# A change to a kernel

A Trainium2 kernel in raw Bass. Each change is traced through the code before it is run; then its result is given, and at the end why.

## The inputs

From the reference program:

~~~python
kernel_name = 'mk_perceiver_d1_seqx_r2_68bc5c'
~~~

The reference program's inputs, by name, type and shape:

~~~text
x: float32 [8, 64, 512]
ctx_1024: float32 [8, 1601, 512]
L0_xattn_W: float32 [512, 512]
L0_xattn_b: float32 [512]
L0_attn_wq: float32 [512, 1024]
L0_attn_wk: float32 [512, 1024]
L0_attn_wv: float32 [512, 1024]
L0_attn_wo: float32 [1024, 512]
L0_attn_proj: float32 [64, 64]
L0_attn_w1: float32 [512, 2048]
L0_attn_b1: float32 [2048]
L0_attn_w2: float32 [2048, 512]
L0_attn_b2: float32 [512]
L0_attn_g1: float32 [512]
L0_attn_beta1: float32 [512]
L0_attn_g2: float32 [512]
L0_attn_beta2: float32 [512]
L0_ffn_w_router: float32 [512, 8]
L0_ffn_w0: float32 [8, 512, 1024]
L0_ffn_w1: float32 [8, 512, 1024]
L0_ffn_wo: float32 [8, 1024, 512]
~~~

## The kernel

This version passes the check below. Parts that the changes do not touch are left out, as marked.

~~~python
import concourse.bass as bass
from concourse import mybir
from contextlib import ExitStack
def perceiver_block(nc, ins, out):
    f32, f32r = mybir.dt.float32, mybir.dt.float32r
    ACT = mybir.ActivationFunctionType
    ALU = mybir.AluOpType
    AX = mybir.AxisListType
    P = 128
    B, S, D = ins["x"].shape
    KEYS = ins["ctx_1024"].shape[1]
    NT = B * S // P
    KD = D // P
    CH = 4
    FULL = KEYS // P
    NC = FULL // CH + 1
    REM = KEYS - FULL * P
    REMP = REM + REM % 2
    NKT = FULL + 1
    assert FULL % CH == 0 and REM > 0
    EPS = 1e-5
    H, DH = 16, 64
    HD = H * DH
    FF = ins["L0_attn_w1"].shape[1]
    E, _, FE = ins["L0_ffn_w0"].shape
    OV = 7
    NB = E + OV
    RING = 3
# ... lines 29 to 32 left out
    with ExitStack() as ctx:
        def sb(name, shape, dt=f32, scope=ctx):
            return scope.enter_context(nc.sbuf_tensor(name, shape, dt))
        def sem(name):
            return ctx.enter_context(nc.semaphore(name))
        bank = [ctx.enter_context(nc.psum_tensor(f"bank{i}", [P, 512], f32)) for i in range(8)]
# ... lines 39 to 93 left out
        zeros = sb("zeros", [P, D])
        ones = sb("ones", [P, P])
        before = sb("before", [P, P])
# ... lines 97 to 101 left out
        x1n = sb("x1n", [P, NT, D], f32, layer)
# ... lines 103 to 109 left out
        proj2 = sb("proj2", [P, P], f32, late)
# ... lines 111 to 117 left out
        v1 = sb("v1", [P, NT, H, DH + 1], f32, late)
        at = [sb(f"at{i}", [P, 4, P], f32, late) for i in range(2)]
        oT_hi = sb("oT_hi", [P, HD // P, P], f32r, late)
        oT_lo = sb("oT_lo", [P, HD // P, P], f32r, late)
# ... lines 122 to 165 left out
        xs = nc.dram_tensor("slots_x", [(NB + 1) * P, D], f32).ap()
        ys = nc.dram_tensor("slots_y", [NB * P, D], f32).ap()
# ... lines 168 to 172 left out
        var_ready, rstd_ready, pn_ready = sem("var_ready"), sem("rstd_ready"), sem("pn_ready")
# ... lines 174 to 186 left out
        avT_hi_ready, avT_lo_ready, xo_done, x1_ready = sem("avT_hi_ready"), sem("avT_lo_ready"), sem("xo_done"), sem("x1_ready")
        stored = sem("stored")
        zeros_ready, slots_zeroed, router_loaded, index_ready, order_ready = sem("zeros_ready"), sem("slots_zeroed"), sem("router_loaded"), sem("index_ready"), sem("order_ready")
# ... lines 190 to 205 left out
        vec_loaded, vec2_loaded = sem("vec_loaded"), sem("vec2_loaded")
        proj_loaded, proj_zero, proj_hi_ready, proj_lo_ready, mask_ready = sem("proj_loaded"), sem("proj_zero"), sem("proj_hi_ready"), sem("proj_lo_ready"), sem("mask_ready")
# ... lines 208 to 210 left out
        v_done, v_ready, v_one = sem("v_done"), sem("v_ready"), sem("v_one")
        a_done, a_ready, o_done, o_ready = sem("a_done"), sem("a_ready"), sem("o_done"), sem("o_ready")
        oT_done, oT_hi_ready, oT_lo_ready = sem("oT_done"), sem("oT_hi_ready"), sem("oT_lo_ready")
        ao_done, xa_ready = sem("ao_done"), sem("xa_ready")
        up_done, gelu_ready, gl_hi_ready, gl_lo_ready, dn_done, x2_ready = sem("up_done"), sem("gelu_ready"), sem("gl_hi_ready"), sem("gl_lo_ready"), sem("dn_done"), sem("x2_ready")
        def unit(name, half, rows=False):
            w = ins[name].rearrange("(k p) n -> p k n", p=P)
            return w[:, KD * half:KD * (half + 1), :] if rows else w[:, :, 512 * half:512 * (half + 1)]
        UNITS = [unit(f"L0_attn_{n}", half) for n in ("wq", "wk", "wv") for half in range(2)]
# ... lines 220 to 222 left out
        NU = len(UNITS)
        USED = [(z_done, 4 * (u + 1)) for u in range(4)] + [(v_done, NT), (v_done, 2 * NT), (ao_done, NT), (ao_done, NT)]
        for i in range(FF // 512):
            USED += [(up_done, 4 * (i + 1)), (dn_done, 4 * (i + 1))]
        def upper(u):
            return w_hi_ready[u % RING], u // RING + 1
        def lower(u):
            return w_lo_ready[u % RING], u // RING + 1
        EU = 6
        POOL_UNITS = (4, 5)
        def expert_unit(e, j):
            w = ins["L0_ffn_" + ("w0", "w1", "w0", "w1", "wo", "wo")[j]]
            w = w[bass.ds(e, 1), :, :].rearrange("o (k p) n -> p (o k) n", p=P)
            return w[:, KD * (j - 4):KD * (j - 3), :] if j >= 4 else w[:, :, 512 * (j // 2):512 * (j // 2 + 1)]
        def turn_of(e, j):
            before = len(range(j, NU, RING)) if j < RING else 0
            return before + e + 1
        def expert_blocks(engine, e):
            most = NB - 1 if isinstance(e, int) else NB - 2
            return [engine.value_load(blocks[0:1, i, bass.ds(e, 1)], min_val=0, max_val=most) for i in range(2)]
        TB = [bank[0], bank[1], bank[2]]
        SB = [bank[3], bank[4]]
        PB = [bank[5], bank[6]]
        VB = bank[7]
        G = FULL + 1
        LO_STEPS = (2, 1, 1, 1)
        PT_SPLIT = [(0, 8), (8, NKT)]
        def groups(c):
            if c < NC - 1:
                return [(CH * c + k, [k]) for k in range(KD)]
            return [(G - 1, list(range(KD)))]
        def width(c):
            return CH * P if c < NC - 1 else REM
        def t_bank(g):
            return TB[g % len(TB)]
        def t_before(b, g):
            if g >= len(TB):
                return G * b + g - len(TB) + 1
            if isinstance(b, int) and b == 0:
                return None
            last = max(h for h in range(G) if h % len(TB) == g)
            return G * (b - 1) + last + 1
        block = ctx.enter_context(nc.Block())
        @block.sync
        def _(sp):
            sp.dma_start(xt[:, :, :], x_v).then_inc(x_loaded, 16)
            sp.dma_start(Wn[:, :, :], ins["L0_xattn_W"].rearrange("(k p) h -> p k h", p=P)).then_inc(W_loaded, 16)
            with nc.allow_non_contiguous_dma(reason="512 bias values, once"):
                sp.dma_start(b_col[:, :], ins["L0_xattn_b"].rearrange("(k p) -> p k", p=P)).then_inc(b_loaded, 16)
            def load_ctx(b, c):
                src = ins["ctx_1024"][b]
                if c < NC - 1:
                    src = src[0:FULL * P, :].rearrange("(p j) d -> p j d", j=FULL)[:, CH * c:CH * (c + 1), :]
                    dst = raw[b % 2][:, CH * c:CH * (c + 1), :]
                else:
                    src, dst = src[FULL * P:KEYS, :], raw[b % 2][0:REM, FULL, :]
                sp.dma_start(dst, src).then_inc(ctx_loaded[b % 2][c], 16)
# ... lines 280 to 290 left out
            sp.dma_start(b_bc[:, :], ins["L0_xattn_b"].partition_broadcast(P)).then_inc(b_loaded, 16)
            sp.wait_ge(x1_ready, NT)
            for name, dst in (("g1", gain), ("beta1", shift), ("b2", b2_bc)):
                sp.dma_start(dst[:, :], ins[f"L0_attn_{name}"].partition_broadcast(P)).then_inc(vec_loaded, 16)
            for u in range(NU):
                if u == 8:
                    sp.wait_ge(xT_lo_ready, KD)
                    for name, dst in (("g2", gain), ("beta2", shift)):
                        sp.dma_start(dst[:, :], ins[f"L0_attn_{name}"].partition_broadcast(P)).then_inc(vec2_loaded, 16)
                if u >= RING:
                    sp.wait_ge(*lower(u - RING))
                sp.dma_start(w_raw[u % RING][:, :, :], UNITS[u]).then_inc(w_loaded[u % RING], 16)
                if u == 0:
                    with nc.allow_non_contiguous_dma(reason="bias values by partition, once"):
                        sp.dma_start(b1_col[:, :], ins["L0_attn_b1"].rearrange("(f p) -> p f", p=P)).then_inc(b1_loaded, 16)
                    sp.wait_ge(proj_zero, 1)
                    for s in range(2):
                        sp.dma_start(proj2[DH * s:DH * (s + 1), DH * s:DH * (s + 1)], ins["L0_attn_proj"]).then_inc(proj_loaded, 16)
            sp.dma_start(w_router[:, :, :], ins["L0_ffn_w_router"].rearrange("(k p) e -> p k e", p=P)).then_inc(router_loaded, 16)
            sp.wait_ge(zeros_ready, 1)
            sp.dma_start(xs.rearrange("(n p) d -> p n d", p=P), zeros[:, :].unsqueeze(1).to_broadcast([P, NB + 1, D])).then_inc(slots_zeroed, 16)
            sp.dma_start(ys[E * P:NB * P, :].rearrange("(n p) d -> p n d", p=P), zeros[:, :].unsqueeze(1).to_broadcast([P, OV, D])).then_inc(slots_zeroed, 16)
            def load_expert(e):
                for j in range(EU):
                    if not (isinstance(e, int) and j >= RING):
                        sp.wait_ge(e_lo_ready[j], turn_of(e, j) - 1)
                    sp.dma_start(e_raw[j][:, :, :], expert_unit(e, j)).then_inc(e_loaded[j], 16)
                    if isinstance(e, int) and j == RING - 1:
                        sp.wait_ge(x2_ready, NT)
# ... lines 320 to 322 left out
            sp.wait_ge(xo_ready, NT)
            sp.dma_start(out_v, xt[:, :, :]).then_inc(stored, 16)
            sp.wait_ge(stored, 16)
        @block.gpsimd
        def _(pool):
            steps = [0]
            def link(ins_):
                steps[0] += 1
                ins_.then_inc(pool_step, 1)
                pool.wait_ge(pool_step, steps[0])
# ... lines 333 to 336 left out
            pool.wait_ge(var_ready, 1)
            nc.gpsimd.tensor_tensor(rstd[:, :], rstd[:, :], mhalf[:, :], ALU.pow).then_inc(rstd_ready, 1)
            def take_pw(b, par):
                if not (isinstance(b, int) and b < 2):
                    pool.wait_ge(qk_done, NC * (b - 1))
                nc.gpsimd.tensor_copy(pw[par][:, :, :], pw_all[:, :, bass.ds(b, 1), :].rearrange("p k o m -> p k (o m)").bitcast(f32))\
                    .then_inc(pw_ready, 1)
            def split_ctx(b, par, c):
                first, last = CH * c, min(CH * (c + 1), NKT)
                pool.wait_ge(nat_hi_ready, NKT * b + last)
                nc.gpsimd.tensor_tensor(nat_lo[:, first:last, :], raw[par][:, first:last, :],
                                        nat_hi[:, first:last, :].bitcast(f32), ALU.subtract).then_inc(nat_lo_ready[c], 1)
            def stage(b, par, queries=True, following=True):
                split_ctx(b, par, 2)
                split_ctx(b, par, 3)
                if queries:
                    take_pw(b + 2, par)
                if following:
                    split_ctx(b + 1, 1 - par, 1)
# ... lines 356 to 361 left out
            with pool.Fori(0, B // 2 - 2) as i:
                stage(2 * i + 1, 1)
                stage(2 * i + 2, 0)
            stage(B - 3, 1)
            stage(B - 2, 0, queries=False)
            stage(B - 1, 1, queries=False, following=False)
            def root(count, t):
                pool.wait_ge(var_ready, count)
                nc.gpsimd.tensor_tensor(rstd[:, t:t + 1], rstd[:, t:t + 1], mhalf[:, t:t + 1], ALU.pow).then_inc(rstd_ready, 1)
            for t in range(NT):
                root(2 * t + 2, t)
                root(2 * t + 3, t)
            pool.wait_ge(x1_ready, NT)
            link(nc.gpsimd.memset(mask[:, :], 1.0))
            link(nc.gpsimd.affine_select(out=mask[:, :], in_=mask[:, :], compare_op=ALU.is_ge, fill=0.0, base=0,
                                         pattern=[[1, P]], channel_multiplier=-1))
            nc.gpsimd.affine_select(out=mask[:, S:P], in_=mask[:, S:P], compare_op=ALU.is_ge, fill=0.0, base=-S,
                                    pattern=[[0, P - S]], channel_multiplier=1).then_inc(mask_ready, 1)
            nc.gpsimd.iota(e_int[:, :], pattern=[[1, E]], base=0, channel_multiplier=0).then_inc(index_ready, 1)
            link(nc.gpsimd.memset(ones[:, :], 1.0))
            nc.gpsimd.affine_select(out=before[:, :], in_=ones[:, :], compare_op=ALU.is_gt, fill=0.0, base=0,
# ... lines 383 to 387 left out
            pool.wait_ge(var_ready, 3 * NT + 2)
            nc.gpsimd.tensor_tensor(rstd[:, :], rstd[:, :], mhalf[:, :], ALU.pow).then_inc(rstd_ready, 1)
            def split_w(e, j):
                pool.wait_ge(e_hi_ready[j], turn_of(e, j))
                nc.gpsimd.tensor_tensor(e_lo[j][:, :, :], e_raw[j][:, :, :], e_hi[j][:, :, :].bitcast(f32),
                                        ALU.subtract).then_inc(e_lo_ready[j], 1)
# ... lines 394 to 410 left out
        def _(act):
# ... lines 412 to 436 left out
            def low_scores(b, c):
                act.wait_ge(qk_done, NC * b + c + 1)
                if not (isinstance(b, int) and b == 0 and c < 2):
                    act.wait_ge(s_ready, NC * b + c - 1)
                nc.scalar.activation(sc_low[c % 2][:, 0:width(c)], SB[c % 2][S:2 * S, 0:width(c)], ACT.Copy).then_inc(s_low, 1)
            def take_av(b):
                act.wait_ge(avt_done, b + 1)
                nc.scalar.activation(avT[:, :, bass.ds(S * b, S)], VB[:, 0:KD * S].rearrange("p (k s) -> p k s", k=KD),
                                     ACT.Copy).then_inc(avt_ready, 1)
            def prob_parts(b):
                for h, (t0, t1) in enumerate(PT_SPLIT):
                    act.wait_ge(pt_done, 2 * b + h + 1)
                    if not (isinstance(b, int) and b == 0):
                        act.wait_ge(pv_done, NC * b)
                    nc.scalar.activation(pT[:, t0:t1, 0:S], PB[h][:, 0:(t1 - t0) * S].rearrange("p (j s) -> p j s", s=S),
                                         ACT.Copy).then_inc(pt_hi, 1)
            def exps(b, par):
                act.wait_ge(max_ready, b + 1)
                if not (isinstance(b, int) and b < 2):
                    act.wait_ge(rinv_ready, b - 1)
                nc.scalar.activation(sc[par][0:S, 0:KEYS], sc[par][0:S, 0:KEYS], ACT.Exp, bias=nbias[par][:, :],
                                     accum_out=rsum[par][:, :]).then_inc(exp_done, 1)
            def split_tiles(b, par, tiles):
                for j in tiles:
                    if j % CH == 0:
                        c = j // CH
                        act.wait_ge(ctx_loaded[par][c], 16 * (b // 2 + 1) if isinstance(b, int) else 16 * ((b - par) // 2 + 1))
                        if not (isinstance(b, int) and b == 0):
                            act.wait_ge(pv_done, NC * (b - 1) + c + 1)
                    nc.scalar.activation(nat_hi[:, j, :], raw[par][:, j, :], ACT.Copy).then_inc(nat_hi_ready, 1)
            def take_low_values(b):
                act.wait_ge(pv_done, NC * (b + 1))
                nc.scalar.activation(pv_low[:, :], VB[S:2 * S, :], ACT.Copy).then_inc(pv_low_ready, 1)
            def scale_values(b):
                act.wait_ge(rinv_ready, b + 1)
                act.wait_ge(av_sum, b + 1)
                nc.scalar.activation(av[0:S, :], pv_low[:, :], ACT.Copy, scale=rinv[:, :]).then_inc(av_ready, 1)
            def stage(b, par, scores=True, values=True, earlier=True, ahead=True):
                n, npar = b + 1, 1 - par
                def tiles(*js):
                    if values:
                        split_tiles(b, par, js)
# ... lines 479 to 528 left out
            nc.scalar.activation(avT_hi[:, :, :], avT[:, :, :], ACT.Copy).then_inc(avT_hi_ready, 1)
            def split_w(u):
                act.wait_ge(w_loaded[u % RING], 16 * (u // RING + 1))
                if u >= RING:
                    act.wait_ge(*USED[u - RING])
                nc.scalar.activation(w_hi[u % RING][:, :, :], w_raw[u % RING][:, :, :], ACT.Copy).then_inc(w_hi_ready[u % RING], 1)
            def upper_xT(n):
                for k in range(KD):
                    act.wait_ge(xT_done, KD * n + k + 1)
                    nc.scalar.activation(xT_hi[:, k, :], bank[k][:, :], ACT.Copy).then_inc(xT_hi_ready, 1)
            act.wait_ge(proj_loaded, 32)
            nc.scalar.activation(proj2_hi[:, :], proj2[:, :], ACT.Copy).then_inc(proj_hi_ready, 1)
            split_w(0)
            upper_xT(0)
            split_w(1)
            split_w(2)
            def upper_z(n):
                act.wait_ge(z_done, n + 1)
                if n >= 2:
                    act.wait_ge(f_done, n - 1)
                nc.scalar.activation(z_hi[n % 2][:, :], bank[n % 2][:, :], ACT.Copy).then_inc(z_hi_ready, 1)
            def exp_neg(n):
                act.wait_ge(neg_ready, n + 1)
                nc.scalar.activation(neg[n % 2][:, :], neg[n % 2][:, :], ACT.Exp).then_inc(e_ready, 1)
# ... lines 553 to 566 left out
            for t in range(NT):
                for half in range(2):
                    act.wait_ge(oT_done, 2 * t + half + 1)
                    if t >= 1:
                        act.wait_ge(ao_done, t)
                    nc.scalar.activation(oT_hi[:, 4 * half:4 * (half + 1), :], bank[4 + half][:, :].rearrange("p (k n) -> p k n", n=P),
                                         ACT.Copy).then_inc(oT_hi_ready, 1)
# ... lines 574 to 588 left out
            def split_e(e, j, wait):
                act.wait_ge(e_loaded[j], 16 * turn_of(e, j))
                act.wait_ge(*wait)
                nc.scalar.activation(e_hi[j][:, :, :], e_raw[j][:, :, :], ACT.Copy).then_inc(e_hi_ready[j], 1)
# ... lines 593 to 601 left out
            def load_rows(b):
                nc.scalar.dma_start(xg[:, :], xs[bass.ds(b * P, P), :]).then_inc(xg_loaded, 16)
            def upper_rows(b):
                act.wait_ge(xgT_done, b + 1)
                nc.scalar.activation(xgT_hi[:, :, :], bank[7][:, :].rearrange("p (k n) -> p k n", n=P), ACT.Copy).then_inc(xgT_hi_ready, 1)
            def silu(b, half):
                act.wait_ge(unit_done[2 * half], b + 1)
                nc.scalar.activation(sg[half][:, :], bank[2 * half][:, :], ACT.Silu).then_inc(silu_ready, 1)
            def upper_hidden(b, half):
                act.wait_ge(hmT_done, 2 * b + half + 1)
                nc.scalar.activation(hmT_hi[half][:, :, :], bank[4 + half][:, :].rearrange("p (k n) -> p k n", n=P),
                                     ACT.Copy).then_inc(hmT_hi_ready, 1)
            def expert_block(b, e, again=False, last=False):
                def split(j):
                    if not again and not last:
                        split_e(e + 1, j, (unit_done[j], b + 1))
# ... lines 618 to 633 left out
                act.wait_ge(y_ready, b + 2)
                nc.scalar.dma_start(ys[bass.ds(b * P, P), :], yb[:, :]).then_inc(last_y_stored if last else y_stored, 16)
            act.wait_ge(slots_ready, 4)
            act.wait_ge(scattered, 16 * 2 * NT)
# ... lines 638 to 652 left out
        def _(dve):
            steps = [0]
            def link(ins_):
                steps[0] += 1
                ins_.then_inc(dve_step, 1)
                dve.wait_ge(dve_step, steps[0])
# ... lines 659 to 667 left out
            link(last)
            nc.vector.tensor_scalar(rstd[:, :], mv[:, :, 1], EPS, None, ALU.add).then_inc(var_ready, 1)
            dve.wait_ge(rstd_ready, 1)
            for t in range(NT):
                nc.vector.tensor_scalar(pn[:, t, :], xt[:, t, :], mv[:, t, 0:1], rstd[:, t:t + 1],
# ... lines 673 to 683 left out
            def evacuate(b, c, between=()):
                for (g, ks), after in zip(groups(c), tuple(between) + (None,) * KD):
                    dve.wait_ge(t_hi, G * b + g + 1)
                    n = width(c) if len(ks) == 1 else REMP
                    nc.vector.tensor_tensor(ct_lo[c % 2][:, ks[0]:ks[-1] + 1, 0:n],
                                            t_bank(g)[:, :].rearrange("p (k n) -> p k n", k=len(ks))[:, :, 0:n],
                                            ct_hi[c % 2][:, ks[0]:ks[-1] + 1, 0:n].bitcast(f32), ALU.subtract).then_inc(t_lo, 1)
                    if after:
                        after()
            def add_scores(b, par, c):
                dve.wait_ge(s_low, NC * b + c + 1)
                if c == 0 and not (isinstance(b, int) and b < 2):
                    dve.wait_ge(pt_done, 2 * (b - 1))
                nc.vector.tensor_tensor(sc[par][0:S, 512 * c:512 * c + width(c)], SB[c % 2][0:S, 0:width(c)],
                                        sc_low[c % 2][:, 0:width(c)], ALU.add).then_inc(s_ready, 1)
            def chunk_max(b, par, c):
                dve.wait_ge(s_ready, NC * b + c + 1)
                return nc.vector.reduce_max(mx4[:, c:c + 1], sc[par][0:S, 512 * c:512 * c + width(c)], AX.X)
            def split_half(b, par, half):
                first, last = CH // 2 * half, CH // 2 * (half + 1)
                dve.wait_ge(nat_hi_ready, NKT * b + last)
                nc.vector.tensor_tensor(nat_lo[:, first:last, :], raw[par][:, first:last, :],
                                        nat_hi[:, first:last, :].bitcast(f32), ALU.subtract).then_inc(nat_lo_ready[0], 1)
            def step_to(ins_, n):
                ins_.then_inc(dve_step, 1)
                dve.wait_ge(dve_step, n)
            base = steps[0]
            def max_stage(b, par):
                n = base + 3 * b
                step_to(chunk_max(b, par, 3), n + 1)
                step_to(nc.vector.reduce_max(mx[:, 0:1], mx4[:, :], AX.X), n + 2)
                step_to(nc.vector.tensor_tensor(mx[:, 1:2], mx[:, 0:1], pb[:, bass.ds(b, 1)], ALU.add), n + 3)
                if not (isinstance(b, int) and b < 2):
                    dve.wait_ge(exp_done, b - 1)
                nc.vector.tensor_tensor(nbias[par][:, :], pb[:, bass.ds(b, 1)], mx[:, 1:2], ALU.subtract).then_inc(max_ready, 1)
            def prob_parts(b):
                for h, (t0, t1) in enumerate(PT_SPLIT):
                    dve.wait_ge(pt_hi, 2 * b + h + 1)
                    nc.vector.tensor_tensor(pT[:, t0:t1, S:2 * S], PB[h][:, 0:(t1 - t0) * S].rearrange("p (j s) -> p j s", s=S),
                                            pT[:, t0:t1, 0:S].bitcast(f32), ALU.subtract).then_inc(pt_lo, 1)
            def sum_values(b):
                dve.wait_ge(pv_low_ready, b + 1)
                nc.vector.tensor_tensor(pv_low[:, :], VB[0:S, :], pv_low[:, :], ALU.add).then_inc(av_sum, 1)
            def stage(b, par, scores=True, values=True, earlier=True, ahead=True):
                n, npar = b + 1, 1 - par
                if earlier:
# ... lines 730 to 772 left out
            def residual(t):
                dve.wait_ge(xo_done, t + 1)
                link(nc.vector.tensor_tensor(xo[:, t, :], bank[t][:, :], b_bc[:, :], ALU.add))
                nc.vector.scalar_tensor_tensor(xt[:, t, :], xo[:, t, :], 0.0, xt[:, t, :], ALU.max, ALU.add).then_inc(x1_ready, 1)
            def tile_stats(src, t):
                link(nc.vector.bn_stats(stats[:, t, :], src[:, t, :]))
                link(nc.vector.bn_aggr(mv[:, t, :], stats[:, t, :]))
                nc.vector.tensor_scalar(rstd[:, t:t + 1], mv[:, t, 1:2], EPS, None, ALU.add).then_inc(var_ready, 1)
            def normalise(dst, src, t):
                return nc.vector.tensor_scalar(dst[:, t, :], src[:, t, :], mv[:, t, 0:1], rstd[:, t:t + 1], ALU.subtract, ALU.mult)
            def gained(src, t, count):
                dve.wait_ge(rstd_ready, count)
                link(nc.vector.scalar_tensor_tensor(xn[:, t, :], src[:, t, :], mv[:, t, 0:1], gain[:, :], ALU.subtract, ALU.mult))
                nc.vector.scalar_tensor_tensor(xn[:, t, :], xn[:, t, :], rstd[:, t:t + 1], shift[:, :], ALU.mult, ALU.add).then_inc(xn_ready, 1)
            for t in range(NT):
                residual(t)
                if t == NT - 1:
                    dve.wait_ge(x1_ready, NT)
                    nc.vector.memset(zeros[:, :], 0.0).then_inc(zeros_ready, 1)
                    nc.vector.memset(proj2[:, :], 0.0).then_inc(proj_zero, 1)
                    nc.vector.memset(v1[:, :, :, DH:DH + 1], 1.0).then_inc(v_one, 1)
                dve.wait_ge(x1_ready, t + 1)
            for t in range(NT):
                tile_stats(xt, t)
                if t >= 1:
                    gained(x1n, t - 1, 2 * t + 1)
                dve.wait_ge(rstd_ready, 2 * t + 2)
                link(normalise(x1n, xt, t))
                tile_stats(x1n, t)
                if t == 0:
                    dve.wait_ge(vec_loaded, 48)
            gained(x1n, NT - 1, 2 * NT + 1)
            def split_w(u):
                dve.wait_ge(*upper(u))
                if u >= RING:
                    dve.wait_ge(*USED[u - RING])
                nc.vector.tensor_tensor(w_lo[u % RING][:, :, :], w_raw[u % RING][:, :, :], w_hi[u % RING][:, :, :].bitcast(f32),
                                        ALU.subtract).then_inc(w_lo_ready[u % RING], 1)
            def lower_xT(n):
                for k in range(KD):
                    dve.wait_ge(xT_hi_ready, KD * n + k + 1)
                    nc.vector.tensor_tensor(xT_lo[:, k, :], bank[k][:, :], xT_hi[:, k, :].bitcast(f32), ALU.subtract).then_inc(xT_lo_ready, 1)
            dve.wait_ge(proj_hi_ready, 1)
            nc.vector.tensor_tensor(proj2_lo[:, :], proj2[:, :], proj2_hi[:, :].bitcast(f32), ALU.subtract).then_inc(proj_lo_ready, 1)
            split_w(0)
            lower_xT(0)
            split_w(1)
            split_w(2)
            def lower_z(n):
                dve.wait_ge(z_hi_ready, n + 1)
                nc.vector.tensor_tensor(z_lo[n % 2][:, :], bank[n % 2][:, :], z_hi[n % 2][:, :].bitcast(f32), ALU.subtract).then_inc(z_lo_ready, 1)
            def negative(n):
                dve.wait_ge(f_done, n + 1)
                nc.vector.tensor_scalar(neg[n % 2][:, :], bank[2 + n % 2][:, :], 0.0, None, ALU.min).then_inc(neg_ready, 1)
            def feature(n):
                dve.wait_ge(e_ready, n + 1)
                nc.vector.scalar_tensor_tensor(phi[n // 8][:, n % 8, :], bank[2 + n % 2][:, :], 0.0, neg[n % 2][:, :],
                                               ALU.max, ALU.add).then_inc(phi_ready, 1)
            for n in range(H):
                lower_z(n)
# ... lines 833 to 840 left out
            for u in range(2):
                dve.wait_ge(v_ready, NT * (u + 1))
                split_w(6 + u)
            dve.wait_ge(mask_ready, 1)
            NG = 4 * NT
            def masked(n):
                dve.wait_ge(a_done, n + 1)
                if n >= 2:
                    dve.wait_ge(o_done, n - 1)
                nc.vector.tensor_tensor(at[n % 2][:, :, :], bank[n % 4][:, :].rearrange("p (h q) -> p h q", h=4),
                                        mask[:, :].unsqueeze(1).to_broadcast([P, 4, P]), ALU.mult).then_inc(a_ready, 1)
            def divided(n):
                t, g, s = n // 4, n // 2 % 2, n % 2
                o = bank[6 + n % 2][:, 0:4 * (DH + 1)].rearrange("p (h d) -> p h d", d=DH + 1)
                dve.wait_ge(o_done, n + 1)
                link(nc.vector.tensor_scalar(den[:, 0, :], o[:, :, DH], 1e-6, None, ALU.add))
                link(nc.vector.reciprocal(den[:, 1, :], den[:, 0, :]))
                if n % 4 == 0 and t >= 2:
                    dve.wait_ge(oT_done, 2 * (t - 1))
                dst = heads[:, t % 2, :].rearrange("p (m s d) -> p m s d", s=2, d=DH)[:, 4 * g:4 * (g + 1), s, :]
                nc.vector.tensor_tensor(dst, o[:, :, 0:DH], den[:, 1, :].unsqueeze(2).to_broadcast([P, 4, DH]), ALU.mult).then_inc(o_ready, 1)
            def lower_oT(t):
                for half in range(2):
                    dve.wait_ge(oT_hi_ready, 2 * t + half + 1)
                    nc.vector.tensor_tensor(oT_lo[:, 4 * half:4 * (half + 1), :], bank[4 + half][:, :].rearrange("p (k n) -> p k n", n=P),
                                            oT_hi[:, 4 * half:4 * (half + 1), :].bitcast(f32), ALU.subtract).then_inc(oT_lo_ready, 1)
            def attended(t):
                dve.wait_ge(ao_done, t + 1)
                nc.vector.tensor_tensor(x1n[:, t, :], x1n[:, t, :], bank[6 + t % 2][:, :], ALU.add).then_inc(xa_ready, 1)
            for t in range(NT):
                for n in range(4 * t, 4 * t + 4):
                    masked(n)
                    if n % 4 >= 1:
                        divided(n - 1)
                divided(4 * t + 3)
                lower_oT(t)
                if t == 0:
                    split_w(8)
                if t == NT - 1:
                    dve.wait_ge(oT_done, 2 * NT)
                    gained(x1n, 2, 2 * NT + 4)
                attended(t)
                dve.wait_ge(xa_ready, t + 1)
                tile_stats(x1n, t)
                if t == NT - 2:
                    dve.wait_ge(vec2_loaded, 32)
                    dve.wait_ge(oT_done, 2 * (NT - 1))
                    gained(x1n, 0, 2 * NT + 2)
                    gained(x1n, 1, 2 * NT + 3)
            gained(x1n, NT - 1, 2 * NT + 5)
            lower_xT(1)
            split_w(9)
            split_w(10)
            for n in range(FF // P):
                dve.wait_ge(gelu_ready, n + 1)
                if n >= 2:
                    dve.wait_ge(dn_done, n - 1)
                nc.vector.tensor_copy(gl_hi[n % 2][:, :], gl[n % 2][:, :]).then_inc(gl_hi_ready, 1)
# ... lines 899 to 911 left out
            for t in range(NT):
                nc.vector.tensor_tensor(xt[:, t, :], xt[:, t, :], bank[4 + t][:, :], ALU.add).then_inc(x2_ready, 1)
            dve.wait_ge(x2_ready, NT)
            for t in range(NT):
# ... lines 916 to 919 left out
            link(last)
            nc.vector.tensor_scalar(rstd[:, :], mv[:, :, 1], EPS, None, ALU.add).then_inc(var_ready, 1)
            dve.wait_ge(rstd_ready, 3 * NT + 2)
            for t in range(NT):
                normalise(xn, xt, t).then_inc(xn_ready, 1)
            dve.wait_ge(index_ready, 1)
            link(nc.vector.tensor_copy(e_idx[:, :], e_int[:, :]))
# ... lines 927 to 929 left out
            def over_tokens(a):
                return a.unsqueeze(1).to_broadcast([P, NT, E])
            def over_experts(a):
                return a.unsqueeze(2).to_broadcast([P, NT, E])
            def split_e(e, j):
                if j not in POOL_UNITS:
                    dve.wait_ge(e_hi_ready[j], turn_of(e, j))
                    nc.vector.tensor_tensor(e_lo[j][:, :, :], e_raw[j][:, :, :], e_hi[j][:, :, :].bitcast(f32),
                                            ALU.subtract).then_inc(e_lo_ready[j], 1)
# ... lines 939 to 942 left out
            for k in range(2):
# ... lines 944 to 948 left out
                if k == 0:
                    link(nc.vector.scalar_tensor_tensor(logits[:, :, :], pick[0][:, :, :], -3e38, logits[:, :, :], ALU.mult, ALU.add))
            nc.vector.tensor_tensor(chosen[:, :, :], pick[0][:, :, :], pick[1][:, :, :], ALU.add).then_inc(chosen_ready, 1)
            nc.vector.tensor_tensor(gap[:, :], best[1][:, :], best[0][:, :], ALU.subtract).then_inc(gap_ready, 1)
            split_e(0, 3)
# ... lines 954 to 975 left out
            def lower_rows(b):
                dve.wait_ge(xgT_hi_ready, b + 1)
                nc.vector.tensor_tensor(xgT_lo[:, :, :], bank[7][:, :].rearrange("p (k n) -> p k n", n=P), xgT_hi[:, :, :].bitcast(f32),
                                        ALU.subtract).then_inc(xgT_lo_ready, 1)
            def hidden(b, half):
                dve.wait_ge(silu_ready, 2 * b + half + 1)
                dve.wait_ge(unit_done[2 * half + 1], b + 1)
                nc.vector.tensor_tensor(hm[half][:, :], bank[2 * half + 1][:, :], sg[half][:, :], ALU.mult).then_inc(hm_ready, 1)
            def lower_hidden(b, half):
                dve.wait_ge(hmT_hi_ready, 2 * b + half + 1)
                nc.vector.tensor_tensor(hmT_lo[half][:, :, :], bank[4 + half][:, :].rearrange("p (k n) -> p k n", n=P),
                                        hmT_hi[half][:, :, :].bitcast(f32), ALU.subtract).then_inc(hmT_lo_ready, 1)
            def expert_block(b, e, again=False, last=False):
                def split(j):
                    if not again and not last:
                        split_e(e + 1, j)
# ... lines 992 to 1022 left out
        def _(pe):
            def product(dst, left, right, first=True, last=True):
                n = len(left)
                for k, ((lh, ll), (rh, rl)) in enumerate(zip(left, right)):
                    nc.tensor.matmul(dst, lh, rh, start=first and k == 0, stop=False)
                    nc.tensor.matmul(dst, lh, rl, start=False, stop=False)
                    mm = nc.tensor.matmul(dst, ll, rh, start=False, stop=last and k == n - 1)
                return mm
            def turn(dst, src, waited):
                if waited:
                    return nc.tensor.matmul(dst, src, ident[0:S, 0:S], start=True, stop=True)
                return nc.tensor.transpose(dst, src, ident[0:S, 0:S])
# ... lines 1035 to 1052 left out
            pe.wait_ge(pb_ready, 1)
            def transposes(b, par, c, some=slice(None)):
                pe.wait_ge(ctx_loaded[par][c], 16 * (b // 2 + 1) if isinstance(b, int) else 16 * ((b - par) // 2 + 1))
                tiles = range(CH * c, min(CH * (c + 1), NKT))
                for g, ks in groups(c)[some]:
# ... lines 1058 to 1067 left out
            def scores(b, par, c):
                g_last = groups(c)[-1][0]
                pe.wait_ge(t_lo, G * b + g_last + 1)
                if c >= 2:
                    pe.wait_ge(s_ready, NC * b + c - 1)
                elif not (isinstance(b, int) and b == 0):
                    pe.wait_ge(s_ready, NC * (b - 1) + NC - 2 + c + 1)
                n = width(c) if c < NC - 1 else REMP
                for k in range(KD):
                    nc.tensor.matmul(SB[c % 2][:, 0:n], pw[par][:, k, :], ct_hi[c % 2][:, k, 0:n], start=k == 0, stop=False)
                    mm = nc.tensor.matmul(SB[c % 2][:, 0:n], pw[par][:, k, :], ct_lo[c % 2][:, k, 0:n], start=False, stop=k == KD - 1)
                mm.then_inc(qk_done, 1)
            def av_transposes(b):
                pe.wait_ge(av_ready, b + 1)
                for k in range(KD):
                    mm = turn(VB[:, k * S:(k + 1) * S], av[:, k * P:(k + 1) * P], k == 0)
                mm.then_inc(avt_done, 1)
            def prob_transposes(b, par):
                pe.wait_ge(exp_done, b + 1)
                for h, (t0, t1) in enumerate(PT_SPLIT):
                    if not (isinstance(b, int) and b == 0):
                        pe.wait_ge(pt_lo, 2 * (b - 1) + h + 1)
                    for j in range(t0, t1):
                        mm = turn(PB[h][:, (j - t0) * S:(j - t0 + 1) * S], sc[par][:, j * P:(j + 1) * P], j == t0)
                    mm.then_inc(pt_done, 1)
            def values_of(b, c):
                if c == 0 and not (isinstance(b, int) and b == 0):
                    pe.wait_ge(avt_ready, b)
                for h, (t0, t1) in enumerate(PT_SPLIT):
                    if CH * c == t0:
                        pe.wait_ge(pt_lo, 2 * b + h + 1)
                pe.wait_ge(nat_lo_ready[c], LO_STEPS[c] * (b + 1))
                for j in range(CH * c, min(CH * (c + 1), NKT)):
                    nc.tensor.matmul(VB[:, :], pT[:, j, :], nat_hi[:, j, :], start=j == 0, stop=False)
                    mm = nc.tensor.matmul(VB[:, :], pT[:, j, :], nat_lo[:, j, :], start=False, stop=j == NKT - 1)
                mm.then_inc(pv_done, 1)
            def stage(b, par, scores_too=True, values=True, earlier=True, ahead=True):
                n, npar = b + 1, 1 - par
                if values:
# ... lines 1107 to 1153 left out
            def parts(u):
                return w_hi[u % RING], w_lo[u % RING]
            def transpose_xn(n):
                for t in range(NT):
                    pe.wait_ge(xn_ready, NT * n + t + 1)
                    for k in range(KD):
                        mm = nc.tensor.transpose(bank[k][:, t * P:(t + 1) * P], xn[:, t, k * P:(k + 1) * P], ident[:, :])
                        if t == NT - 1:
                            mm.then_inc(xT_done, 1)
                pe.wait_ge(xT_lo_ready, KD * (n + 1))
            xT = [(xT_hi[:, k, :], xT_lo[:, k, :]) for k in range(KD)]
            def columns(u, m):
                hi, lo = parts(u)
                return [(hi[:, k, m * P:(m + 1) * P], lo[:, k, m * P:(m + 1) * P]) for k in range(KD)]
            def rows(u):
                hi, lo = parts(u)
                return [(hi[:, k, :], lo[:, k, :]) for k in range(KD)]
            pe.wait_ge(x1_ready, NT)
            transpose_xn(0)
            def features(n):
                pe.wait_ge(z_lo_ready, n + 1)
                if n >= 2:
                    pe.wait_ge(phi_ready, n - 1)
                product(bank[2 + n % 2][:, :], [(proj2_hi[:, :], proj2_lo[:, :])], [(z_hi[n % 2][:, :], z_lo[n % 2][:, :])]).then_inc(f_done, 1)
            pe.wait_ge(proj_lo_ready, 1)
            for n in range(H):
                u = n // 4
                if n % 4 == 0:
                    pe.wait_ge(*lower(u))
                if n >= 2:
                    pe.wait_ge(z_lo_ready, n - 1)
                product(bank[n % 2][:, :], columns(u, n % 4), xT).then_inc(z_done, 1)
                if n >= 1:
                    features(n - 1)
            features(H - 1)
            for u in range(2):
                pe.wait_ge(*lower(4 + u))
                for t in range(NT):
                    n = NT * u + t
                    if n >= 2:
                        pe.wait_ge(v_ready, n - 1)
                    product(bank[4 + n % 2][:, :], [(hi[:, t * P:(t + 1) * P], lo[:, t * P:(t + 1) * P]) for hi, lo in xT],
                            rows(4 + u)).then_inc(v_done, 1)
            pe.wait_ge(v_ready, 2 * NT)
            pe.wait_ge(v_one, 1)
            pe.wait_ge(phi_ready, H)
            def weights(n):
                t, g, s = n // 4, n // 2 % 2, n % 2
                if n >= 4:
                    pe.wait_ge(a_ready, n - 3)
                half = slice(DH * s, DH * (s + 1))
                for m in range(4):
                    k, q = (phi[i][half, 4 * g + m, t * P:(t + 1) * P] for i in (1, 0))
                    mm = nc.tensor.matmul(bank[n % 4][:, m * P:(m + 1) * P], k, q, start=True, stop=True)
                mm.then_inc(a_done, 1)
            def weighted(n):
                t, g, s = n // 4, n // 2 % 2, n % 2
                pe.wait_ge(a_ready, n + 1)
                if n >= 2:
                    pe.wait_ge(o_ready, n - 1)
                if t and n % 4 < 2:
                    pe.wait_ge(xa_ready, t)
                for m in range(4):
                    head = 2 * (4 * g + m) + s
                    mm = nc.tensor.matmul(bank[6 + n % 2][:, m * (DH + 1):(m + 1) * (DH + 1)], at[n % 2][:, m, :], v1[:, t, head, :],
                                          start=True, stop=True)
                mm.then_inc(o_done, 1)
            for t in range(NT):
                for n in range(4 * t, 4 * t + 4):
                    weights(n)
                    if n % 4 >= 1:
                        weighted(n - 1)
                weighted(4 * t + 3)
                pe.wait_ge(o_ready, 4 * t + 4)
                for half in range(2):
                    if t >= 1:
                        pe.wait_ge(oT_lo_ready, 2 * t - 1 + half)
                    for k in range(4):
                        at_ = (4 * half + k) * P
                        mm = nc.tensor.transpose(bank[4 + half][:, k * P:(k + 1) * P], heads[:, t % 2, at_:at_ + P], ident[:, :])
                    mm.then_inc(oT_done, 1)
                pe.wait_ge(oT_lo_ready, 2 * t + 2)
                pe.wait_ge(*lower(6))
                pe.wait_ge(*lower(7))
                product(bank[6 + t % 2][:, :], [(oT_hi[:, k, :], oT_lo[:, k, :]) for k in range(HD // P)],
                        rows(6) + rows(7)).then_inc(ao_done, 1)
            transpose_xn(1)
            def down(n):
                if n % 4 == 0:
                    pe.wait_ge(*lower(9 + 2 * (n // 4)))
                hi, lo = parts(9 + 2 * (n // 4))
                pe.wait_ge(gl_lo_ready, n + 1)
                for t in range(NT):
                    left = (gl_hi[n % 2][:, t * P:(t + 1) * P], gl_lo[n % 2][:, t * P:(t + 1) * P])
                    mm = product(bank[4 + t][:, :], [left], [(hi[:, n % 4, :], lo[:, n % 4, :])], n == 0, n == FF // P - 1)
                mm.then_inc(dn_done, 1)
            for n in range(FF // P):
                u = 8 + 2 * (n // 4)
                if n % 4 == 0:
                    pe.wait_ge(*lower(u))
                if n >= 2:
                    pe.wait_ge(gelu_ready, n - 1)
                product(bank[n % 2][:, :], columns(u, n % 4), xT).then_inc(up_done, 1)
                if n >= 1:
                    down(n - 1)
# ... lines 1259 to 1279 left out
            def rows_transposed(b):
                pe.wait_ge(xg_loaded, 16 * (b + 1))
                for k in range(KD):
                    mm = nc.tensor.transpose(bank[7][:, k * P:(k + 1) * P], xg[:, k * P:(k + 1) * P], ident[:, :])
                mm.then_inc(xgT_done, 1)
            def unit_rows(j):
                return [(e_hi[j][:, k, :], e_lo[j][:, k, :]) for k in range(KD)]
            def up(e, j):
                pe.wait_ge(e_lo_ready[j], turn_of(e, j))
                product(bank[j][:, :], [(xgT_hi[:, k, :], xgT_lo[:, k, :]) for k in range(KD)], unit_rows(j)).then_inc(unit_done[j], 1)
            def hidden_transposed(b, half):
                pe.wait_ge(hm_ready, 2 * b + half + 1)
                for k in range(4):
                    mm = nc.tensor.transpose(bank[4 + half][:, k * P:(k + 1) * P], hm[half][:, k * P:(k + 1) * P], ident[:, :])
                mm.then_inc(hmT_done, 1)
            def down_half(b, e, half):
                pe.wait_ge(e_lo_ready[4 + half], turn_of(e, 4 + half))
                pe.wait_ge(hmT_lo_ready, 2 * b + half + 1)
                product(bank[6][:, :], [(hmT_hi[half][:, k, :], hmT_lo[half][:, k, :]) for k in range(4)], unit_rows(4 + half),
                        half == 0, half == 1).then_inc(unit_done[4 + half], 1)
# ... lines 1300 to 1328 left out
def kernel(**inputs):
# ... lines 1330 to 1335 left out
    for name in inputs:
        a = _np.ascontiguousarray(inputs[name])
        arrays[f"in_{name}_dram"] = a
        args[name] = nc.dram_tensor(f"in_{name}_dram", a.shape, _mybir.dt.from_np(a.dtype), kind="ExternalInput").ap()
    out = nc.dram_tensor("out_0_dram", inputs["x"].shape, _mybir.dt.float32, kind="ExternalOutput").ap()
# ... lines 1341 to 1344 left out
~~~

## The check

Each version is built for the chip and then run in the instruction-level simulator with its race detector on. The run must end, and the outputs must be finite and agree with the reference within bounds. A version can fail by a data race, a semaphore race, a deadlock, NaN or inf, wrong values, a read of memory that it has not written, or a refusal by the build. The simulator fills memory that was never written with NaN and refuses most reads of bytes that still belong to an earlier tile.

## Change 1, to the kernel above

~~~diff
--- before.py
+++ after.py
@@ -368,9 +368,9 @@
             def root(count, t):
                 pool.wait_ge(var_ready, count)
                 nc.gpsimd.tensor_tensor(rstd[:, t:t + 1], rstd[:, t:t + 1], mhalf[:, t:t + 1], ALU.pow).then_inc(rstd_ready, 1)
-            for t in range(NT):
-                root(2 * t + 2, t)
-                root(2 * t + 3, t)
+            for n in range(2):
+                for t in range(NT):
+                    root(2 + n * NT + t, t)
             pool.wait_ge(x1_ready, NT)
             link(nc.gpsimd.memset(mask[:, :], 1.0))
             link(nc.gpsimd.affine_select(out=mask[:, :], in_=mask[:, :], compare_op=ALU.is_ge, fill=0.0, base=0,
@@ -536,9 +536,9 @@
                 for k in range(KD):
                     act.wait_ge(xT_done, KD * n + k + 1)
                     nc.scalar.activation(xT_hi[:, k, :], bank[k][:, :], ACT.Copy).then_inc(xT_hi_ready, 1)
+            split_w(0)
             act.wait_ge(proj_loaded, 32)
             nc.scalar.activation(proj2_hi[:, :], proj2[:, :], ACT.Copy).then_inc(proj_hi_ready, 1)
-            split_w(0)
             upper_xT(0)
             split_w(1)
             split_w(2)
@@ -786,21 +786,17 @@
                 nc.vector.scalar_tensor_tensor(xn[:, t, :], xn[:, t, :], rstd[:, t:t + 1], shift[:, :], ALU.mult, ALU.add).then_inc(xn_ready, 1)
             for t in range(NT):
                 residual(t)
-                if t == NT - 1:
-                    dve.wait_ge(x1_ready, NT)
-                    nc.vector.memset(zeros[:, :], 0.0).then_inc(zeros_ready, 1)
-                    nc.vector.memset(proj2[:, :], 0.0).then_inc(proj_zero, 1)
-                    nc.vector.memset(v1[:, :, :, DH:DH + 1], 1.0).then_inc(v_one, 1)
                 dve.wait_ge(x1_ready, t + 1)
-            for t in range(NT):
                 tile_stats(xt, t)
-                if t >= 1:
-                    gained(x1n, t - 1, 2 * t + 1)
-                dve.wait_ge(rstd_ready, 2 * t + 2)
+            nc.vector.memset(proj2[:, :], 0.0).then_inc(proj_zero, 1)
+            for t in range(NT):
+                dve.wait_ge(rstd_ready, 2 + t)
                 link(normalise(x1n, xt, t))
                 tile_stats(x1n, t)
                 if t == 0:
                     dve.wait_ge(vec_loaded, 48)
+                else:
+                    gained(x1n, t - 1, NT + 1 + t)
             gained(x1n, NT - 1, 2 * NT + 1)
             def split_w(u):
                 dve.wait_ge(*upper(u))
@@ -817,6 +813,8 @@
             split_w(0)
             lower_xT(0)
             split_w(1)
+            nc.vector.memset(zeros[:, :], 0.0).then_inc(zeros_ready, 1)
+            nc.vector.memset(v1[:, :, :, DH:DH + 1], 1.0).then_inc(v_one, 1)
             split_w(2)
             def lower_z(n):
                 dve.wait_ge(z_hi_ready, n + 1)
@@ -847,7 +845,7 @@
                 dve.wait_ge(a_done, n + 1)
                 if n >= 2:
                     dve.wait_ge(o_done, n - 1)
-                nc.vector.tensor_tensor(at[n % 2][:, :, :], bank[n % 4][:, :].rearrange("p (h q) -> p h q", h=4),
+                nc.vector.tensor_tensor(at[n % 2][:, :, :], bank[n % 3][:, :].rearrange("p (h q) -> p h q", h=4),
                                         mask[:, :].unsqueeze(1).to_broadcast([P, 4, P]), ALU.mult).then_inc(a_ready, 1)
             def divided(n):
                 t, g, s = n // 4, n // 2 % 2, n % 2
@@ -866,27 +864,29 @@
                                             oT_hi[:, 4 * half:4 * (half + 1), :].bitcast(f32), ALU.subtract).then_inc(oT_lo_ready, 1)
             def attended(t):
                 dve.wait_ge(ao_done, t + 1)
-                nc.vector.tensor_tensor(x1n[:, t, :], x1n[:, t, :], bank[6 + t % 2][:, :], ALU.add).then_inc(xa_ready, 1)
+                nc.vector.tensor_tensor(x1n[:, t, :], x1n[:, t, :], bank[3][:, :], ALU.add).then_inc(xa_ready, 1)
             for t in range(NT):
                 for n in range(4 * t, 4 * t + 4):
                     masked(n)
                     if n % 4 >= 1:
                         divided(n - 1)
+                    elif t >= 1:
+                        lower_oT(t - 1)
+                        if t == 1:
+                            split_w(8)
                 divided(4 * t + 3)
-                lower_oT(t)
-                if t == 0:
-                    split_w(8)
-                if t == NT - 1:
-                    dve.wait_ge(oT_done, 2 * NT)
-                    gained(x1n, 2, 2 * NT + 4)
-                attended(t)
-                dve.wait_ge(xa_ready, t + 1)
-                tile_stats(x1n, t)
-                if t == NT - 2:
-                    dve.wait_ge(vec2_loaded, 32)
-                    dve.wait_ge(oT_done, 2 * (NT - 1))
-                    gained(x1n, 0, 2 * NT + 2)
-                    gained(x1n, 1, 2 * NT + 3)
+                if t >= 1:
+                    attended(t - 1)
+                    dve.wait_ge(xa_ready, t)
+                    tile_stats(x1n, t - 1)
+            lower_oT(NT - 1)
+            dve.wait_ge(vec2_loaded, 32)
+            dve.wait_ge(oT_done, 2 * NT)
+            for t in range(NT - 1):
+                gained(x1n, t, 2 * NT + 2 + t)
+            attended(NT - 1)
+            dve.wait_ge(xa_ready, NT)
+            tile_stats(x1n, NT - 1)
             gained(x1n, NT - 1, 2 * NT + 5)
             lower_xT(1)
             split_w(9)
@@ -1199,31 +1199,24 @@
             pe.wait_ge(phi_ready, H)
             def weights(n):
                 t, g, s = n // 4, n // 2 % 2, n % 2
-                if n >= 4:
-                    pe.wait_ge(a_ready, n - 3)
+                if n >= 3:
+                    pe.wait_ge(a_ready, n - 2)
                 half = slice(DH * s, DH * (s + 1))
                 for m in range(4):
                     k, q = (phi[i][half, 4 * g + m, t * P:(t + 1) * P] for i in (1, 0))
-                    mm = nc.tensor.matmul(bank[n % 4][:, m * P:(m + 1) * P], k, q, start=True, stop=True)
+                    mm = nc.tensor.matmul(bank[n % 3][:, m * P:(m + 1) * P], k, q, start=True, stop=True)
                 mm.then_inc(a_done, 1)
             def weighted(n):
                 t, g, s = n // 4, n // 2 % 2, n % 2
                 pe.wait_ge(a_ready, n + 1)
                 if n >= 2:
                     pe.wait_ge(o_ready, n - 1)
-                if t and n % 4 < 2:
-                    pe.wait_ge(xa_ready, t)
                 for m in range(4):
                     head = 2 * (4 * g + m) + s
                     mm = nc.tensor.matmul(bank[6 + n % 2][:, m * (DH + 1):(m + 1) * (DH + 1)], at[n % 2][:, m, :], v1[:, t, head, :],
                                           start=True, stop=True)
                 mm.then_inc(o_done, 1)
-            for t in range(NT):
-                for n in range(4 * t, 4 * t + 4):
-                    weights(n)
-                    if n % 4 >= 1:
-                        weighted(n - 1)
-                weighted(4 * t + 3)
+            def heads_transposed(t):
                 pe.wait_ge(o_ready, 4 * t + 4)
                 for half in range(2):
                     if t >= 1:
@@ -1232,11 +1225,32 @@
                         at_ = (4 * half + k) * P
                         mm = nc.tensor.transpose(bank[4 + half][:, k * P:(k + 1) * P], heads[:, t % 2, at_:at_ + P], ident[:, :])
                     mm.then_inc(oT_done, 1)
-                pe.wait_ge(oT_lo_ready, 2 * t + 2)
-                pe.wait_ge(*lower(6))
-                pe.wait_ge(*lower(7))
-                product(bank[6 + t % 2][:, :], [(oT_hi[:, k, :], oT_lo[:, k, :]) for k in range(HD // P)],
-                        rows(6) + rows(7)).then_inc(ao_done, 1)
+            def projected(t, part):
+                if part == 0:
+                    pe.wait_ge(oT_lo_ready, 2 * t + 2)
+                    pe.wait_ge(*lower(6))
+                    pe.wait_ge(*lower(7))
+                    if t >= 1:
+                        pe.wait_ge(xa_ready, t)
+                some = slice(2 * part, 2 * part + 2)
+                mm = product(bank[3][:, :], [(oT_hi[:, k, :], oT_lo[:, k, :]) for k in range(HD // P)][some],
+                             (rows(6) + rows(7))[some], part == 0, part == 3)
+                if part == 3:
+                    mm.then_inc(ao_done, 1)
+            for t in range(NT):
+                weights(4 * t)
+                if t >= 1:
+                    heads_transposed(t - 1)
+                weights(4 * t + 1)
+                for i in range(4):
+                    weighted(4 * t + i)
+                    if t >= 1:
+                        projected(t - 1, i)
+                    if i < 2:
+                        weights(4 * t + i + 2)
+            heads_transposed(NT - 1)
+            for part in range(4):
+                projected(NT - 1, part)
             transpose_xn(1)
             def down(n):
                 if n % 4 == 0:
~~~

### Trace

1. Hunks in order.
   - Pool: the `root` calls become two passes, counts 2..5 then 6..9 (var_ready, rstd_ready, rstd).
   - ACT: `split_w(0)` moves before the proj2 copy (w_hi[0], w_raw[0], proj2_hi).
   - DVE: `tile_stats(xt, t)` joins the residual loop. The proj2 memset follows it. Normalise and gained get new counts (mv, rstd, x1n, xn).
   - DVE: the zeros and v1 memsets move after `split_w(1)` (zeros_ready, v_one).
   - DVE masked: bank n % 4 becomes n % 3. `attended` reads bank[3].
   - DVE attention loop: lower_oT, split_w(8), attended and tile_stats run one t later. The gained calls for 0..2 come before `attended(NT - 1)`.
   - PE: weights use n % 3 with a new wait, the xa_ready wait in weighted is dropped, and heads_transposed and projected (bank[3], four parts) are pipelined one t behind.

2. Sizes. One bank holds 512 fp32, `transpose_xn` writes columns `t * P:(t + 1) * P` of `bank[k]`, `residual(t)` reads `bank[t]`, and down uses `bank[4 + t]`, so NT = 4 fits. The 512-wide halves and the four-k rearranges of a bank give KD = 4 and D = 512. HD = 1024, so HD // P = 8.

3. Do the statistics counts match? var_ready is 1 beforehand. The four `tile_stats(xt, t)` bring it to 2..5, and pool waits 2 + t and raises rstd_ready to 2..5. DVE waits `2 + t`, normalises through `link`, then `tile_stats(x1n, t)` gives var_ready 6 + t. `gained(x1n, t - 1, NT + 1 + t)` waits 6 at t = 1 and 8 at t = 3, the roots of tiles 0 and 2. The last waits 9. rstd[:, t] is rewritten by DVE only after the linked normalise has read it. These counts close.

4. Can the startup deadlock? SP loads gain, shift and b2_bc after `x1_ready` 4, which all residuals reach with no wait on SP beyond the loads that it issues before that wait. SP then loads w_raw[0] and waits `proj_zero`. That memset precedes `dve.wait_ge(vec_loaded, 48)`. ACT's `split_w(0)` needs only w_loaded[0] at 16, which SP issues before waiting for proj_zero. DVE still waits proj_hi_ready, which ACT raises next. No cycle.

5. Moved memsets: SP waits `zeros_ready` only after all NU unit loads, and DVE reaches that memset after split_w(1), which needs units 0 and 1 only. PE waits `v_one` before any `weighted`. The column DH of v1 is written before its first read. Both close.

6. Score banks. weights(3) waits a_ready 1, so masked(0) has left bank 0; weights(15) waits a_ready 13, so masked(12) has left bank 0. Bank 3's last feature read is covered by `pe.wait_ge(phi_ready, H)`. at[n % 2] is guarded by `o_done, n - 1`.

7. Does the pipelined order hang? Take t = 1.
   - PE: weights(4), heads_transposed(0) (o_ready 4), weights(5) (a_ready 3), weighted(4), projected(0, 0) (oT_lo_ready 2), weights(6), and so on to projected(0, 3), which gives ao_done 1.
   - DVE: masked(4), lower_oT(0), split_w(8), masked(5), divided(4), ..., divided(7), attended(0) (ao_done 1).
   - ACT copies oT_hi for tile 0 on oT_done 1 and 2. At t = 2, projected(1, 0) waits xa_ready 1, raised by attended(0). At the end projected(3, 0) waits xa_ready 3, raised by attended(2) before DVE's `oT_done, 2 * NT` wait.

   No wait is circular in the printed lines. ACT's lines after the oT_hi copy are left out.

8. Is the split product right? Parts 0..3 take k 0-1, 2-3, 4-5, 6-7. start is set only at part 0's first matmul, and other matmuls in between write banks 0-2 and 6-7. The Trainium skill's PSUM page confines the clearing of bits to the bank written, so the open group in bank 3 survives. It closes.

9. heads: divided(8) writes slot 0 after oT_done 2, i.e. after heads_transposed(0). The gained calls for 0..2 wait oT_done 8, at least as strong as the earlier 6 and 8. Their rstd counts 10, 11, 12 match var_ready 10, 11, 12 from the delayed tile_stats; the pool roots that serve them are left out.

10. Who next writes bank 3 after projected(3)? On PE, `for part in range(4): projected(NT - 1, part)` is followed directly by `transpose_xn(1)`. Its first trip is `pe.wait_ge(xn_ready, 5)`, then transposes into `bank[k][:, 0:128]` for k = 0..3, bank[3] included. The reader of the projection is `attended(3)`, which reads `bank[3][:, :]`. Does xn_ready 5 follow that read?

11. DVE order at the tail: lower_oT(3), vec2_loaded, oT_done 8, gained 0, 1, 2 (xn_ready 5, 6, 7), then `attended(NT - 1)` waiting ao_done 4. So xn_ready 5, 6 and 7 are raised before attended(3) is issued. PE may therefore transpose tiles 0, 1 and 2 into bank[3] columns 0..383 with no wait on xa_ready 4. Only xn_ready 8, from the final gained, comes after attended(3), and it protects columns 384..511 alone.

12. Does another line order it? `projected` waits xa_ready t before its own first write, at most 3. `transpose_xn` contains only the xn_ready wait before its writes and xT_lo_ready after them. Its body and its call are printed. The old code put the projection in bank `6 + t % 2`, which these transposes never touch. ao_done 4 releases the DVE read and at the same moment PE goes on to write the same bank. The PSUM page names exactly this pair, a TensorE write and a VectorE read of one bank and quadrant, as a collision that the hardware does not arbitrate.

13. Banks 0..2 in the same transposes are safe: weighted(15) waited a_ready 16, so every masked read is over.

14. Forecast: all counts and the pipelining close, but the read of bank[3] by attended(3) is unordered with PE's transposes of tiles 0..2. The missing order exists on every schedule, so the race detector should report it before any wrong value is compared. The expected failure is a data race on PSUM bank 3.

Verdict before the run: it fails with a data race (chance of passing: 3 in 100).

### Result

The version failed with a data race.

~~~text
PsumBankConflict: PSUM bank conflict (core 0): DVE READ(bank3) and the earlier PE WRITE(bank3) both use PSUM bank 3, partitions 0-31, and nothing orders them: the earlier instruction is PE instruction #1796 and engine DVE is only synchronized with PE instructions through #1784.
Prior Instruction I-5063 :  PE Matmult out=[dt.float32@bank3_set+256:[[512, 128], [1, 128]]] in=[dt.float32@ident_set:[[128, 128], [1, 128]], dt.float32@xn_set+1408:[[2048, 128], [1, 128]]] start_tensor_calc=True stop_tensor_calc=True is_transpose=True tile_size=(128, 128) tile_position=(0, 0) 
Current Instruction I-2603 : DVE TensorTensor wait:S[ao_done]>=4 out=[dt.float32@x1n_set+1536:[[2048, 128], [1, 512]]] in=[dt.float32@x1n_set+1536:[[2048, 128], [1, 512]], dt.float32@bank3_set:[[512, 128], [1, 512]]] op=AluOpType.add  update:S[xa_ready]++1
~~~

## Trying a fix

Steps 10 to 12 found it. `bank3_set+256` with `xn_set+1408` is tile 2, k = 3, PE #1796; `x1n_set+1536` is `attended(3)`, ordered after PE only through #1784. PE must wait for `xa_ready` NT before `transpose_xn(1)`; that keeps the shared bank 3 and the early `gained` calls.

~~~diff
--- before.py
+++ after.py
@@ -1252,4 +1252,5 @@
             for part in range(4):
                 projected(NT - 1, part)
+            pe.wait_ge(xa_ready, NT)
             transpose_xn(1)
             def down(n):
~~~

Count 4 of `xa_ready` is raised only by `attended(3)`, so every transpose into bank 3 now follows its read. `attended(3)` needs `ao_done` 4, which PE raises before the new wait, and the three earlier `gained` calls need nothing from the transposes, so no cycle appears. The remaining risk is a second fault behind the left-out Pool or ACT lines. Chance of passing: 90 in 100.

The patched version passed the check.

The pass confirms that the wait orders bank 3; the patched version was not run on a chip. The patch cures the fault. It holds back more than bank 3 needs: transposes of tiles 0..2 into banks 0..2 wait too, so their overlap with `attended(NT - 1)` is given up. Projecting the last tile into `bank[7]`, whose `divided` readers are covered by `o_ready`, would likely avoid that; its later users rest partly on left-out lines.

## Why change 1 failed

Two engines may not use one PSUM bank and quadrant at once with nothing to order them; the check's message and the Trainium skill's PSUM page both give this rule. The original kernel released tiles 0..2 early as well, but projected into `bank[6 + t % 2]`, which these transposes do not touch. A chip can meet the same fault (not run): a collision is not arbitrated, and transposes that land before `attended(NT - 1)` reads overwrite columns of the product.

The trace in hindsight. The forecast of the trace was right, and steps 10 to 12 decided it. Step 4's "no wait on SP" for the residuals, step 7's ACT order and step 9's pool roots rested partly on left-out lines. The patched version, which differs by one wait, passed as a whole. For the simulator that settles the doubts about the semaphore counts, the moved memsets, the three-bank score rotation and the split accumulation in bank 3, though no run tested those hunks alone. No second fault showed.

To carry over. When a result moves to another PSUM bank, find the next access to that bank by another engine, inside the loop and after its last trip, and check that some chain of waits puts it after the last read of the result: here `xn_ready` for tiles 0..2 was raised before `attended(NT - 1)`.
